# A change to a kernel

A Trainium2 kernel in raw Bass. Each change is traced through the code before it is run; then its result is given, and at the end why.

## The inputs

The reference program's inputs, by name, type and shape:

~~~text
x: float32 [4, 512, 512]
ctx_1024: float32 [4, 512, 256]
L0_attn_Wqkv_w: float32 [4096, 512]
L0_attn_Wqkv_b: float32 [4096]
L0_attn_lambda_q1: float32 [128]
L0_attn_lambda_k1: float32 [128]
L0_attn_lambda_q2: float32 [128]
L0_attn_lambda_k2: float32 [128]
L0_attn_subln_w: float32 [256]
L0_attn_out_w: float32 [512, 2048]
L0_attn_out_b: float32 [512]
L0_xattn_in_proj_w: float32 [512, 256]
L0_xattn_conv_w: float32 [512, 1, 4]
L0_xattn_conv_b: float32 [512]
L0_xattn_x_proj_w: float32 [48, 512]
L0_xattn_dt_proj_w: float32 [512, 16]
L0_xattn_dt_proj_b: float32 [512]
L0_xattn_A_log: float32 [512, 16]
L0_xattn_D: float32 [512]
L0_ffn_sw1: float32 [256, 512]
L0_ffn_swg: float32 [256, 512]
L0_ffn_sw2: float32 [512, 256]
L0_ffn_rw1: float32 [16, 256, 128]
L0_ffn_rwg: float32 [16, 256, 128]
L0_ffn_rw2: float32 [16, 128, 256]
L0_ffn_Wg: float32 [16, 512]
L0_ffn_Wdown: float32 [128, 512]
L0_ffn_Wup: float32 [512, 128]
L0_ffn_biases: float32 [16]
~~~

## The kernel

This version passes the check below. Parts that the changes do not touch are left out, as marked.

~~~python
import math
from contextlib import ExitStack
import concourse.bass as bass
from concourse import mybir
F32 = mybir.dt.float32
F32R = mybir.dt.float32r
BF16 = mybir.dt.bfloat16
ALU = mybir.AluOpType
ACT = mybir.ActivationFunctionType
AX = mybir.AxisListType
P = 128
B, T, HID = 4, 512, 512
# ... lines 13 to 28 left out
NE = 16
# ... lines 30 to 58 left out
def setup(nc, d, s):
    with ExitStack() as ctx:
        def sb(name, shape, dt=F32):
            return ctx.enter_context(nc.sbuf_tensor(name, shape, dt))
# ... lines 63 to 109 left out
def scan_inputs(nc, d, s, ctx, place, banks, ahead):
# ... lines 111 to 131 left out
    psX = banks[:, 4:8, :]
    psD = psX[0:RANK + 2 * NS, 1, :]
    names = ("in_loaded", "cols_loaded", "weights_loaded", "ctx_loaded0", "ctx_loaded1", "raw_loaded",
             "pad_zero", "inproj_done", "pad_done", "conv_step", "tanh_done", "u_done", "xdbl_ps",
             "xdbl_sb", "dt_ps", "v_done", "act_step", "guess_done", "recip_done", "z_done",
             "square_done", "poly_step", "dt_done", "dtu_done", "dtu_last", "x_hi", "x_lo", "ud_done",
             "bc_stored", "xs_stored", "y_stored", "dt_stored0", "dt_stored1", "dtu_stored0", "dtu_stored1")
    S = {n: ctx.enter_context(nc.semaphore("in_" + n)) for n in names}
    CH = KT * T // 2
    def half(buf, h):
        return buf[:, 2 * h:2 * h + 2, :]
    def sync(sp):
        def load_ctx(b):
            sp.dma_start(ctxT[:, b % 2, :, :], d["ctxT"][b].rearrange("k p t -> p k t")) \
                .then_inc(S[f"ctx_loaded{b % 2}"], 16)
        def load_raw(b):
            sp.dma_start(xraw[:, :].rearrange("p (k t) -> p k t", k=KT), d["xT"][b].rearrange("k p t -> p k t")) \
                .then_inc(S["raw_loaded"], 16)
        def store(name, b, h, buf, sem):
            sp.dma_start(d[name][b][:, 2 * h * T:2 * (h + 1) * T], half(buf, h).rearrange("p c t -> p (c t)")) \
                .then_inc(S[sem], 16)
        sp.dma_start(win[:, :, :], d["inT"].rearrange("(k p) n -> p k n", p=P)).then_inc(S["in_loaded"], 16)
        load_ctx(0)
        sp.dma_start(cols[:, :, :], d["scan_cols"]).then_inc(S["cols_loaded"], 16)
# ... lines 156 to 166 stand in the diff
                sp.wait_ge(S["xdbl_sb"], p)
                sp.dma_start(d["bc"][p - 1], xdbl[RANK:, :]).then_inc(S["bc_stored"], 16)
# ... lines 169 to 187 stand in the diff
                sp.wait_ge(S["dtu_done"], 2 * p - 1)
                store("dtu", p - 1, 0, dtu, "dtu_stored0")
                sp.wait_ge(S["dt_done"], 2 * p)
                store("dt", p - 1, 1, dt, "dt_stored1")
                if p < B:
                    sp.wait_ge(S["dtu_done"], 2 * p)
# ... lines 194 to 200 stand in the diff
            if b >= B:
                return
            if c == 0:
                pe.wait_ge(S[f"ctx_loaded{b % 2}"], 16 * (b // 2 + 1))
            if b > 0:
                pe.wait_ge(S["u_done"], 2 * (b - 1) + c // 2 + 1)
                if c == 1:
                    pe.wait_ge(S["xdbl_sb"], b)
            for k in range(2):
                mm = nc.tensor.matmul(psX[:, c, :], win[:, k, c * P:(c + 1) * P], ctxT[:, b % 2, k, :],
                                      start=k == 0, stop=k == 1)
            mm.then_inc(S["inproj_done"], 1)
        def dt_project(b, c):
            if b < 0:
                return
            pe.wait_ge(S["xdbl_sb"], b + 1)
            if b > 0:
                pe.wait_ge(S["dt_done"], 2 * (b - 1) + c // 2 + 1)
            nc.tensor.matmul(psV[:, c, :], wdt[:, c * P:(c + 1) * P], xdbl[0:RANK, :],
                             start=True, stop=True).then_inc(S["dt_ps"], 1)
# ... lines 221 to 228 stand in the diff
            dt_project(p - 1, 2)
            dt_project(p - 1, 3)
            if p < B:
                if p == 0:
                    pe.wait_ge(S["weights_loaded"], 32)
                for c in range(CT):
                    pe.wait_ge(S["u_done"], 2 * p + c // 2 + 1)
                    mm = nc.tensor.matmul(psD, wxp[:, c, :], u[:, p % 2, c, :], start=c == 0, stop=c == CT - 1)
                mm.then_inc(S["xdbl_ps"], 1)
    def scalar(act):
        step = chained(act, S["act_step"])
        def pad(b, c):
            if b < B:
                act.wait_ge(S["inproj_done"], CT * b + c + 1)
                nc.scalar.copy(xpad[:, c, TAPS - 1:], psX[:, c, :]).then_inc(S["pad_done"], 1)
        def magnitude(b, h):
            if b >= 0:
                for c in (2 * h, 2 * h + 1):
                    act.wait_ge(S["dt_ps"], CT * b + c + 1)
                    nc.scalar.activation(v[:, c, :], psV[:, c, :], ACT.Identity,
                                         bias=cols[:, c, TAPS + 1:TAPS + 2]).then_inc(S["v_done"], 1)
                act.wait_ge(S["v_done"], CT * b + 2 * h + 2)
                step(nc.scalar.activation(half(z, h), half(v, h), ACT.Abs))
        def guess(b, h):
            if b >= 0:
                step(nc.scalar.activation(half(e, h), half(z, h), ACT.Exp, scale=-1.0))
                step(nc.scalar.activation(half(z2, h), half(e, h), ACT.Ln, bias=s["two"][:, :]))
                nc.scalar.activation(half(psV, h), half(z2, h), ACT.Exp, scale=-1.0) \
                    .then_inc(S["guess_done"], 1)
        def square(b, h):
            if b >= 0:
                act.wait_ge(S["z_done"], 2 * b + h + 1)
                step(nc.scalar.activation(half(z2, h), half(z, h), ACT.Square))
                nc.scalar.activation(half(psV, h), half(z2, h), ACT.Copy, scale=ATANH[4]) \
                    .then_inc(S["square_done"], 1)
        act.wait_ge(S["cols_loaded"], 16)
        for p in range(B + 1):
            if p > 0:
                act.wait_ge(S["xdbl_ps"], p)
# ... lines 268 to 286 stand in the diff
                    act.wait_ge(S["xs_stored"], 32 * p)
                for n in range(2):
                    cut = slice(n * CH, (n + 1) * CH)
                    nc.scalar.copy(xhi[:, cut], xraw[:, cut]).then_inc(S["x_hi"], 1)
            if p < B:
                for c in range(CT):
                    act.wait_ge(S["conv_step"], 16 * p + 8 * (c // 2) + 7 + c % 2)
                    nc.scalar.activation(th[:, c, :], psX[:, c, :], ACT.Tanh).then_inc(S["tanh_done"], 1)
                nc.scalar.preload_act_table_set("natural_log_exp_and_others")
# ... lines 296 to 305 stand in the diff
                for c in range(CT):
                    nc.scalar.activation(ud[:, c, :], u[:, (p - 1) % 2, c, :], ACT.Copy,
                                         scale=s["Dcol"][:, c:c + 1]).then_inc(S["ud_done"], 1)
    def gpsimd(pool):
        def scaled(b, h):
            if b >= 0:
                pool.wait_ge(S["recip_done"], 2 * b + h + 1)
                nc.gpsimd.tensor_tensor(half(z, h), half(z2, h), half(e, h), ALU.mult) \
                    .then_inc(S["z_done"], 1)
        def drive(b, h):
            pool.wait_ge(S["dt_done"], 2 * b + h + 1)
            if b > 0:
                pool.wait_ge(S[f"dtu_stored{h}"], 16 * b)
            nc.gpsimd.tensor_tensor(half(dtu, h), half(dt, h), half(u[:, b % 2], h), ALU.mult) \
                .then_inc(S["dtu_done"], 1)
        nc.gpsimd.memset(xpad[:, :, 0:TAPS - 1], 0.0).then_inc(S["pad_zero"], 1)
        for p in range(B + 1):
            scaled(p - 1, 0)
            scaled(p - 1, 1)
            if p < B:
                for n in range(2):
                    cut = slice(n * CH, (n + 1) * CH)
                    pool.wait_ge(S["x_hi"], 2 * p + n + 1)
                    nc.gpsimd.tensor_tensor(xlo[:, cut], xraw[:, cut], xhi[:, cut].bitcast(F32), ALU.subtract) \
                        .then_inc(S["x_lo"], 1)
            if p == B:
                ahead["gpsimd"](pool, S)
# ... lines 333 to 336 left out
    def vector(dve):
# ... lines 338 to 358 left out
                                               ALU.subtract, ALU.mult).then_inc(S["recip_done"], 1)
        def silu(b, h):
            if b < B:
                dve.wait_ge(S["tanh_done"], CT * b + 2 * h + 2)
                dve.wait_ge(S["conv_step"], 16 * b + 8 * h + 8)
                if b >= 2:
                    dve.wait_ge(S["dtu_done"], 2 * (b - 2) + h + 1)
                    dve.wait_ge(S["ud_done"], CT * (b - 1))
                nc.vector.scalar_tensor_tensor(half(u[:, b % 2], h), half(th, h), 1.0, half(psX, h),
                                               ALU.add, ALU.mult).then_inc(S["u_done"], 1)
        def softplus(b, h):
            if b < 0:
                return
            dve.wait_ge(S["square_done"], 2 * b + h + 1)
            q = half(psV, h)
            for n in (3, 2, 1):
                step(nc.vector.scalar_tensor_tensor(q, q, ATANH[n], half(z2, h), ALU.add, ALU.mult))
            step(nc.vector.scalar_tensor_tensor(q, q, ATANH[0], half(z, h), ALU.add, ALU.mult))
            if b > 0:
                dve.wait_ge(S[f"dt_stored{h}"], 16 * b)
                dve.wait_ge(S["dtu_done"], 2 * (b - 1) + h + 1)
            nc.vector.scalar_tensor_tensor(half(dt, h), half(v, h), 0.0, q, ALU.max, ALU.subtract) \
                .then_inc(S["dt_done"], 1)
        dve.wait_ge(S["cols_loaded"], 16)
# ... lines 383 to 405 stand in the diff
            .then_inc(S["dtu_last"], 1)
    return S, (sync, tensor, scalar, gpsimd, vector)
Q_TILES = (1, 2, 0, 3)
IT = G * B
NU_ATT = 8 * IT
NM = 4 * IT
NPROJ = 8 * IT
AHEAD = 7
TILE_COL = (QC, QC + HD, 0, HD, 2 * HD, 3 * HD, QC + KC, QC + KC + HD)
NPIECE = B * CT * NS
NSTATE = B * NS
NDRIVE = 2 * NSTATE
NB = 2
NSTAGE = 12
def split_pairs(g):
    table = {}
    for c in range(8):
        at = 8 * (4 * g - 1) + (c - 5 if c < 6 else c - 4)
        table[at] = 12 * g + c
    return table
W_AT = {}
for _g in range(1, G):
    W_AT.update(split_pairs(_g))
VB_AT = {8 * (4 * _g - 1) + 4: _g for _g in range(1, G)}
class Place:
    def __init__(self, nc, at=None):
        self.nc, self.where, self.mark = nc, {}, None
        self.at = (nc.sbuf_base + 31) // 32 * 32 if at is None else at
# ... lines 434 to 440 left out
def attend_and_scan(nc, d, s, ctx, place, banks, early):
# ... lines 442 to 479 left out
    def proj_bank(r):
        return banks[:, 4 + r % 3 if r < AHEAD else 4, :]
# ... lines 482 to 484 left out
    names = ("bias_loaded", "bias_scaled", "subln_scaled", "one_done", "stage_loaded0", "stage_loaded1",
# ... lines 486 to 493 left out
    S = {n: ctx.enter_context(nc.semaphore(n)) for n in names}
# ... lines 495 to 504 left out
    def load_stage(sp, n):
        g, c = divmod(n, NSTAGE)
        buf = stage[:, n % 2, :]
        if n >= 2:
            sp.wait_ge(S["stage_lo"], n - 1)
        if c < 8:
            src = d["w"][g].rearrange("p (k n) -> p k n", k=KT)[:, :, TILE_COL[c]:TILE_COL[c] + HD]
            sp.dma_start(buf.rearrange("p (k n) -> p k n", k=KT), src) \
                .then_inc(S[f"stage_loaded{n % 2}"], 16)
        else:
            sp.dma_start(buf, d["ow"][g][:, (c - 8) * HID:(c - 7) * HID]) \
                .then_inc(S[f"stage_loaded{n % 2}"], 16)
# ... lines 517 to 520 left out
    def load_x(sp, it, h):
        for n in range(2):
            src = d["xs"][it % B, n].rearrange("p (k t) -> p k t", k=KT)
            sp.dma_start(f32(x[n][:, :, h * CTX:(h + 1) * CTX]), src[:, :, h * CTX:(h + 1) * CTX]) \
                .then_inc(S[("xa_loaded", "xb_loaded")[h]], 16)
    def load_half(sp, buf, name, b, h):
        sp.dma_start(half(buf, h), d[name][b][:, 2 * h * T:2 * (h + 1) * T]) \
            .then_inc(S[f"{name}_loaded{h}"], 16)
    def load_b(sp, n):
        b, r = divmod(n, NS)
        sp.dma_start(Bn[:, n % NB, :], d["bc"][b][r:r + 1, :].broadcast_to([P, T])) \
            .then_inc(S[f"b_loaded{n % NB}"], 16)
    def load_c(sp, n):
        b, r = divmod(n, NS)
        sp.dma_start(Cn[:, n % NB, :], d["bc"][b][NS + r:NS + r + 1, :].broadcast_to([P, T])) \
            .then_inc(S[f"c_loaded{n % NB}"], 16)
    def ahead_scan(sp, F):
        for h in range(2):
            sp.wait_ge(F[f"dtu_stored{h}"], 16)
            load_half(sp, dtu, "dtu", 0, h)
            sp.wait_ge(F[f"dt_stored{h}"], 16)
            load_half(sp, dt, "dt", 0, h)
        sp.wait_ge(F["bc_stored"], 16)
        for n in range(2):
            load_c(sp, n)
    def ahead_rows(sp, F):
# ... lines 547 to 557 stand in the diff
                load_vb(sp, 0)
    def sync(sp, F):
        def acc_rows(name, m):
            row = (m // TT % B * TT + Q_TILES[m % TT]) * P
            return d[name][row:row + P, :]
        def load_acc(m):
            sp.dma_start(acc[:, m % 2, :], acc_rows("x" if m < NM // G else "acc", m)) \
                .then_inc(S[f"acc_loaded{m % 2}"], 16)
# ... lines 566 to 580 stand in the diff
                early["sync"](sp, S)
            if p < NM and p % 4 == 0 and p // 4 + 1 < IT:
                sp.wait_ge(S["proj_done"], 2 * p + 7)
                load_x(sp, p // 4 + 1, 0)
                sp.wait_ge(S["proj_done"], 2 * p + 8)
                load_x(sp, p // 4 + 1, 1)
            if r == NS - 1 and b + 1 < B:
                sp.wait_ge(S["dA_done"], 64 * (b + 1) - 2)
                load_half(sp, dt, "dt", b + 1, 0)
            if 2 * p + 4 in W_AT and W_AT[2 * p + 4] % NSTAGE < 2:
                load_stage(sp, W_AT[2 * p + 4])
            if 2 * p + 5 in W_AT and W_AT[2 * p + 5] % NSTAGE < 2:
                load_stage(sp, W_AT[2 * p + 5])
            if 2 * p + 4 in VB_AT:
                load_vb(sp, VB_AT[2 * p + 4])
            if 2 * p in W_AT:
                load_stage(sp, W_AT[2 * p] + 2)
            if 1 <= p < NSTATE - 1:
                sp.wait_ge(S["gated"], 2 * p)
                load_c(sp, p + 1)
            if r == NS - 1 and b + 1 < B:
                sp.wait_ge(S["dbu_done"], 2 * NS * (b + 1))
                load_half(sp, dtu, "dtu", b + 1, 1)
                sp.wait_ge(S["dA_done"], 64 * (b + 1))
                load_half(sp, dt, "dt", b + 1, 1)
            if p >= 2:
                store_acc(p - 2)
            if p + 2 < NSTATE:
                sp.wait_ge(S["dbu_done"], 2 * p + 2)
                load_b(sp, p + 2)
            if 2 * p + 1 in W_AT:
                load_stage(sp, W_AT[2 * p + 1] + 2)
            if p % 16 == 1 and p < NM:
                load_stage(sp, NSTAGE * (p // 16) + 10)
                load_stage(sp, NSTAGE * (p // 16) + 11)
            if r == NS - 2 and b + 1 < B:
                sp.wait_ge(S["dbu_done"], 2 * NS * (b + 1) - 1)
                load_half(sp, dtu, "dtu", b + 1, 0)
            if 2 <= p < NM:
                sp.wait_ge(S[f"acc_stored{p % 2}"], 16 * (p // 2))
                load_acc(p)
# ... lines 622 to 628 stand in the diff
            if r >= AHEAD:
                pe.wait_ge(S["proj_lo"], r)
            elif r >= 3:
                pe.wait_ge(S["proj_lo"], r - 2)
            psP = proj_bank(r)
            if c < 2:
                pe.wait_ge(S[("xa_loaded", "xb_loaded")[c]], 32 * (it + 1))
            if j == 0:
                pe.wait_ge(S["stage_lo"], NSTAGE * g + (1, 1, 2, 3, 4, 5, 7, 7)[c] + 1)
            if c < 2:
                for m in range(2):
                    for k in range(KT):
                        mm = three(psP[:, m * CTX:(m + 1) * CTX], w, x,
                                   lambda a: a[:, k, TILE_COL[m]:TILE_COL[m] + HD],
                                   lambda a: a[:, k, c * CTX:(c + 1) * CTX], k == 0, k == KT - 1)
            elif c < 6:
                c0 = TILE_COL[c]
                for k in range(KT):
                    mm = three(psP[:, :], w, x, lambda a: a[:, k, c0:c0 + HD], lambda a: a[:, k, :],
                               k == 0, k == KT - 1)
            else:
                if c == 6 and j == 0:
                    pe.wait_ge(S["vb_lo"], g + 1)
                for t in range(2):
                    out = psP[:, t * E2:(t + 1) * E2]
                    t0 = (2 * (c - 6) + t) * P
                    for k in range(KT):
                        three(out, x, w, lambda a: a[:, k, t0:t0 + P], lambda a: a[:, k, QC + KC:GC],
                              k == 0, False)
                    nc.tensor.matmul(out, one[:, :], vb[0][:, :], start=False, stop=False)
                    mm = nc.tensor.matmul(out, one[:, :], vb[1][:, :], start=False, stop=True)
            mm.then_inc(S["proj_done"], 1)
# ... lines 661 to 681 left out
            it, n = divmod(m, 4)
            nk = Q_TILES[n] + 1
            if n == 0:
                pe.wait_ge(S["proj_lo"], 8 * it + 8)
            if m > 0:
                pe.wait_ge(S["head_done"], m)
            for h in range(2):
                pe.wait_ge(S["pt_lo"], 2 * m + h + 1)
                for kt in range(nk):
                    mm = three(psPV[:, h, :], pT, v, lambda a: a[:, h, kt, :],
                               lambda a: a[:, it % 2, kt, :], kt == 0, kt == nk - 1)
            mm.then_inc(S["pv_done"], 1)
        def turn_heads(m):
            pe.wait_ge(S["head_done"], m + 1)
            if m > 0:
                pe.wait_ge(S["acc_done"], m)
            for r in range(4):
                mm = nc.tensor.transpose(psO[:, r * P:(r + 1) * P],
                                         head[:, r // 2, (r % 2) * P:(r % 2 + 1) * P], s["ident"][:, :])
            mm.then_inc(S["ot_done"], 1)
        def project_out(m):
            pe.wait_ge(S["ot_lo"], m + 1)
            if m % 16 == 0:
                pe.wait_ge(S["stage_lo"], NSTAGE * (m // 16 + 1))
# ... lines 706 to 715 stand in the diff
        for p in range(NM + 2):
            if p < NM:
                scores(2 * p)
            if 1 <= p <= NM:
                turn_probs(2 * p - 1)
            if 2 * p + AHEAD < NPROJ:
                project(2 * p + AHEAD)
            if 1 <= p <= NM:
                values(p - 1)
            if p < NM:
                scores(2 * p + 1)
            if p >= 2:
                project_out(p - 2)
            if p < NM:
                turn_probs(2 * p)
            if 2 * p + 1 + AHEAD < NPROJ:
                project(2 * p + 1 + AHEAD)
            if 1 <= p <= NM:
                turn_heads(p - 1)
    def scalar(act, F, stages=None, blocks=()):
        def stage_high(n):
            g, c = divmod(n, NSTAGE)
            act.wait_ge(S[f"stage_loaded{n % 2}"], 16 * (n // 2 + 1))
            if c < 8:
# ... lines 740 to 756 left out
        def proj_high(r):
            it, c = divmod(r, 8)
            psP = proj_bank(r)
            act.wait_ge(S["proj_done"], r + 1)
            if c < 2:
                for m in range(2):
                    ins = nc.scalar.activation(kT[0][:, it % 2, m, c * CTX:(c + 1) * CTX],
                                               psP[:, m * CTX:(m + 1) * CTX], ACT.Identity,
                                               bias=bias[:, it // B, 4 + m:5 + m])
                ins.then_inc(S["proj_hi"], 1)
            elif c < 6:
                nc.scalar.activation(qT[0][:, it % 2, c - 2, :], psP[:, :], ACT.Identity,
                                     bias=bias[:, it // B, c - 2:c - 1]).then_inc(S["proj_hi"], 1)
            else:
                t = 2 * (c - 6)
                nc.scalar.copy(v[0][:, it % 2, t:t + 2, :].rearrange("p a b -> p (a b)"), psP[:, :]) \
                    .then_inc(S["proj_hi"], 1)
# ... lines 774 to 803 left out
            nc.scalar.activation(rms[:, m % 2, :], var[:, m % 2, :], ACT.Ln, scale=2.0) \
                .then_inc(S["ln_done"], 1)
            act.wait_ge(S["ln_done"], m + 1)
            nc.scalar.activation(rms[:, m % 2, :], rms[:, m % 2, :], ACT.Exp, scale=-0.5) \
                .then_inc(S["guess_done"], 1)
        def scale_heads(m):
            for h in range(2):
                act.wait_ge(S["rms_step"], 2 * m + h + 1)
                ins = nc.scalar.activation(head[:, h, :], psPV[:, h, :], ACT.Copy,
                                           scale=fac[:, m % 2, h:h + 1])
            ins.then_inc(S["head_done"], 1)
        def heads_high(m):
            act.wait_ge(S["ot_done"], m + 1)
            if m > 0:
                act.wait_ge(S["out_done"], m)
            nc.scalar.copy(hT[0][:, :, :].rearrange("p r t -> p (r t)"), psO[:, :]).then_inc(S["ot_hi"], 1)
        def decay(i):
            b, r = divmod(i, CT * NS)
            state, ct = divmod(r, CT)
            if i > 0:
                act.wait_ge(S["scan_done"], i)
            if r in (0, 2):
                act.wait_ge(S[f"dt_loaded{r // 2}"], 16 * (b + 1))
            nc.scalar.activation(dA[:, :], dt[:, ct, :], ACT.Exp,
# ... lines 828 to 836 stand in the diff
        if stages is not None:
            for n in stages:
# ... lines 839 to 852 stand in the diff
        proj_high(6)
        for p in range(NM + 2):
            if 1 <= p <= NM:
                turned_high(2 * p - 1)
            if p < NM:
                softmax(2 * p)
                decay(4 * p + 1)
            if 2 * p + AHEAD < NPROJ:
                proj_high(2 * p + AHEAD)
            if 2 * p in W_AT:
                stage_high(W_AT[2 * p])
            if 2 * p in VB_AT:
                vb_high(VB_AT[2 * p])
            if p % 16 == 2 and p < NM:
                stage_high(NSTAGE * (p // 16) + 10)
                stage_high(NSTAGE * (p // 16) + 11)
            if 1 <= p <= NM:
                squares(p - 1)
            if p < NM:
                decay(4 * p + 2)
                softmax(2 * p + 1)
            if 1 <= p <= NM:
                guess(p - 1)
            if p < NM:
                decay(4 * p + 3)
# ... lines 878 to 880 left out
            if p == 1:
                act.wait_ge(F["y_stored"], 32 * B)
                for h in range(2):
                    act.wait_ge(F[f"dt_stored{h}"], 16 * B)
# ... lines 885 to 888 left out
            if 2 * p + 1 + AHEAD < NPROJ:
                proj_high(2 * p + 1 + AHEAD)
# ... lines 891 to 896 left out
    def vector(dve, F, stages=None, blocks=()):
# ... lines 898 to 915 left out
        def proj_low(r):
            it, c = divmod(r, 8)
            psP = proj_bank(r)
            dve.wait_ge(S["proj_hi"], r + 1)
            if c < 2:
                for m in range(2):
                    hi, lo = (k_[:, it % 2, m, c * CTX:(c + 1) * CTX] for k_ in kT)
                    ins = nc.vector.scalar_tensor_tensor(lo, psP[:, m * CTX:(m + 1) * CTX],
                                                         bias[:, it // B, 4 + m:5 + m], f32(hi),
                                                         ALU.add, ALU.subtract)
                ins.then_inc(S["proj_lo"], 1)
            elif c < 6:
                hi, lo = (q_[:, it % 2, c - 2, :] for q_ in qT)
                nc.vector.scalar_tensor_tensor(lo, psP[:, :], bias[:, it // B, c - 2:c - 1], f32(hi),
                                               ALU.add, ALU.subtract).then_inc(S["proj_lo"], 1)
            else:
                t = 2 * (c - 6)
                dst = [v[n][:, it % 2, t:t + 2, :].rearrange("p a b -> p (a b)") for n in range(2)]
                nc.vector.tensor_tensor(dst[1], psP[:, :], f32(dst[0]), ALU.subtract) \
                    .then_inc(S["proj_lo"], 1)
# ... lines 936 to 976 left out
            nc.vector.tensor_tensor(hT[1][:, :, :].rearrange("p r t -> p (r t)"), psO[:, :],
                                    f32(hT[0][:, :, :].rearrange("p r t -> p (r t)")),
                                    ALU.subtract).then_inc(S["ot_lo"], 1)
        def accumulate(m):
            dve.wait_ge(S["out_done"], m + 1)
            dve.wait_ge(S[f"acc_loaded{m % 2}"], 16 * (m // 2 + 1))
            nc.vector.tensor_tensor(acc[:, m % 2, :], psO[:, :], acc[:, m % 2, :], ALU.add) \
                .then_inc(S["acc_done"], 1)
        def scan(i):
            dve.wait_ge(S["dA_done"], i + 1)
            dve.wait_ge(S["dbu_done"], i // 2 + 1)
            row = st[:, i // 2 % 4, i % 2, :]
            nc.vector.tensor_tensor_scan(row, dA[:, :], row, 0.0, ALU.mult, ALU.add) \
                .then_inc(S["scan_done"], 1)
        def start(n):
            stage_low(n)
            if n == 3:
                vb_low(0)
        if stages is not None:
            for n in stages:
                start(n)
            for r in blocks:
                if r == 0:
# ... lines 1000 to 1008 stand in the diff
            if p < NM:
                row_max(2 * p)
            if 1 <= p <= NM:
                turned_low(2 * p - 1)
            if p < NM:
                scan(4 * p)
                combine(2 * p)
            if 2 * p + AHEAD < NPROJ:
                proj_low(2 * p + AHEAD)
            if 2 * p in W_AT:
                stage_low(W_AT[2 * p])
            if 2 * p in VB_AT:
                vb_low(VB_AT[2 * p])
            if p % 16 == 2 and p < NM:
                stage_low(NSTAGE * (p // 16) + 10)
                stage_low(NSTAGE * (p // 16) + 11)
            if p < NM:
                scan(4 * p + 1)
                row_max(2 * p + 1)
            if 1 <= p <= NM:
                variance(p - 1)
            if p < NM:
                scan(4 * p + 2)
# ... lines 1032 to 1043 left out
            if p < NM:
                scan(4 * p + 3)
            if 2 * p + 1 + AHEAD < NPROJ:
                proj_low(2 * p + 1 + AHEAD)
# ... lines 1048 to 1051 left out
    def ahead_scaled(dve):
        dve.wait_ge(S["bias_loaded"], 32)
        nc.vector.tensor_scalar(subln[:, :], subln[:, :], LAMBDA_INIT - 1.0, None, ALU.mult) \
            .then_inc(S["subln_scaled"], 1)
        nc.vector.tensor_scalar(bias[:, :, 0:4], bias[:, :, 0:4], SCALE, None, ALU.mult) \
            .then_inc(S["bias_scaled"], 1)
        nc.vector.tensor_copy(one[:, :], s["ones"][0:1, :]).then_inc(S["one_done"], 1)
        dve.wait_ge(S["bias_scaled"], 1)
        dve.wait_ge(S["subln_scaled"], 1)
    def gpsimd(pool, F, first=False):
        def added(k):
            return k + 1 - 2 * (k // (2 * NS)) - min(k % (2 * NS) + 1, 2)
        def drive(k):
            state, h = divmod(k, 2)
            b, r = divmod(state, NS)
            pool.wait_ge(S[f"b_loaded{state % NB}"], 16 * (state // NB + 1))
            if r == 0:
                pool.wait_ge(S[f"dtu_loaded{h}"], 16 * (b + 1))
            if k >= 4 and (k - 4) // 2 % NS == 0:
                pool.wait_ge(S["gated"], k - 3)
            elif k >= 4:
                pool.wait_ge(S["piece_done"], added(k - 4))
            nc.gpsimd.tensor_tensor(st[:, k % 4], dtu[:, 2 * h:2 * h + 2, :],
                                    Bn[:, state % NB, :].unsqueeze(1).broadcast_to([P, 2, T]),
                                    ALU.mult).then_inc(S["dbu_done"], 1)
        if first:
            pool.wait_ge(F["z_done"], 2 * B)
            pool.wait_ge(F["dtu_done"], 2 * (B - 1))
            pool.wait_ge(F["ud_done"], CT * (B - 1))
            pool.wait_ge(F["xdbl_ps"], B)
            for k in range(3):
                drive(k)
            return
        for k in range(NDRIVE):
            state, h = divmod(k, 2)
            b, r = divmod(state, NS)
            pool.wait_ge(S["scan_done"], 2 * k + 2)
            pool.wait_ge(S[f"c_loaded{state % NB}"], 16 * (state // NB + 1))
            if r == 0:
                if b > 0:
                    pool.wait_ge(S[f"y_added{h}"], 16 * b)
                to = y[:, 2 * h:2 * h + 2, :]
            else:
                to = st[:, k % 4]
            nc.gpsimd.tensor_tensor(to, st[:, k % 4],
                                    Cn[:, state % NB, :].unsqueeze(1).broadcast_to([P, 2, T]),
                                    ALU.mult).then_inc(S["gated"], 1)
            if r > 0:
                pool.wait_ge(S["gated"], k + 1)
                nc.gpsimd.tensor_tensor(y[:, 2 * h:2 * h + 2, :], y[:, 2 * h:2 * h + 2, :],
                                        st[:, k % 4], ALU.add).then_inc(S["piece_done"], 1)
            if k + 3 < NDRIVE:
                drive(k + 3)
            if r == NS - 1:
                pool.wait_ge(S["piece_done"], added(k))
                nc.gpsimd.dma_start(d["y"][b][:, 2 * h * T:2 * (h + 1) * T], half(y, h), accum_op=ALU.add) \
# ... lines 1108 to 1114 stand in the diff
    4: (("shared", 2), ("shared", 3),),
    6: (("output", 1), ("output", 2),),
    13: (("output", 3),),
    18: (("turn", 0),),
    19: (("turn", 1),),
    21: (("turn", 2),),
    24: (("turn", 3),),
    29: (("x2T", 0), ("x2T", 1), ("x2T", 2),),
    31: (("x2T", 3),),
    33: (("gate0", 0),),
}
ACT_AT = {
    9: (("guess1", 0),),
    11: (("tanh", 0),),
    13: (("tanh", 1),),
    14: (("tanh", 2),),
    15: (("tanh", 3),),
    17: (("guess3", 0),),
    26: (("guess2", 0),),
    27: (("norm2", 0), ("norm2", 1), ("norm2", 2), ("norm2", 3), ("x2T", 0), ("x2T", 1),),
    28: (("x2T", 2),),
    30: (("x2T", 3),),
    33: (("gate0", 0),),
}
# ... lines 1139 to 1195 left out
def expert_phase(nc, d, s, ctx, place, banks):
# ... lines 1197 to 1228 left out
    rows = place.over("xl_hi", "route_rows", [NE, 2, T])
    wT, logits = rows[:, 0, :], rows[:, 1, :]
# ... lines 1231 to 1244 left out
    S = {n: ctx.enter_context(nc.semaphore("ffn_" + n)) for n in names}
# ... lines 1246 to 1248 left out
    def load_chunk(sp, n):
        before = [m for m in range(n) if SLOT[m] == SLOT[n]]
        if before:
            sp.wait_ge(S["cw_lo"], before[-1] + 1)
        elif SLOT[n] >= 3:
# ... lines 1254 to 1264 left out
    def load_x(sp, b, h):
        sp.dma_start(xw[:, 2 * h:2 * h + 2, :],
                     d["acc"].rearrange("(b t p) n -> b p t n", b=B, p=P)[b, :, 2 * h:2 * h + 2, :]) \
            .then_inc(S[f"acc_loaded{h}"], 16)
# ... lines 1269 to 1278 left out
    def prepare_pe(pe, b, kind, n):
        if kind == "turn":
            if n == 0:
                pe.wait_ge(S["yg_done"], CT * (b + 1))
            elif b > 0:
                pe.wait_ge(S["x2_added"], TT * b + n)
            elif n >= 2:
# ... lines 1286 to 1290 left out
        elif kind == "x2T":
# ... lines 1292 to 1299 left out
        elif kind == "gate0":
# ... lines 1301 to 1305 left out
        elif kind == "gate1":
# ... lines 1307 to 1316 left out
    def prepare_act(act, b, kind, n):
        if kind == "guess1":
            guess(act, b, 1)
        elif kind == "guess2":
            guess(act, b, 2)
        elif kind == "tanh":
# ... lines 1323 to 1328 left out
        elif kind == "norm2":
# ... lines 1330 to 1334 left out
        elif kind == "x2T":
            act.wait_ge(S["x2T_done"], KT * b + n + 1)
            nc.scalar.copy(x2T[0][:, n, :], x2T_bank(b, n)).then_inc(S["x2T_hi"], 1)
        elif kind == "gate0":
            act.wait_ge(S["logits_ps"], b + 1)
            nc.scalar.copy(logits, psM[0:NE, :]).then_inc(S["logits_sb"], 1)
        elif kind == "gate1":
# ... lines 1342 to 1344 left out
    def free_x(eng, b):
        if b == 1:
            eng.wait_ge(S["cw_lo"], NCH)
        elif b > 1:
# ... lines 1349 to 1354 left out
    def prepare_dve(dve, step, b, kind, n):
# ... lines 1356 to 1359 left out
        elif kind in ("var1", "var2"):
            nc.vector.tensor_scalar(var[:, :], mv[:, :, 1], EPS, None, ALU.add).then_inc(S["var_done"], 1)
        elif kind == "newton1":
            refine(dve, step, b, 1)
        elif kind == "newton2":
            refine(dve, step, b, 2)
        elif kind == "norm1":
            nc.vector.tensor_scalar(xw[:, n, :], xw[:, n, :], mv[:, n, 0:1], rstd[:, n:n + 1],
                                    ALU.subtract, ALU.mult).then_inc(S["norm_done"], 1)
        elif kind == "norm2":
# ... lines 1370 to 1373 left out
        elif kind == "gmul":
# ... lines 1375 to 1378 left out
        elif kind == "turn":
# ... lines 1380 to 1382 left out
        elif kind == "x2T":
# ... lines 1384 to 1386 left out
    def prepare_pool(pool, b, kind, n):
# ... lines 1388 to 1390 left out
        elif kind == "yx":
# ... lines 1392 to 1407 left out
    def wait_gbank(eng, *user):
        i = G_AT[user] - 2
        if i >= 0:
# ... lines 1411 to 1413 left out
            elif kind == "xl":
                eng.wait_ge(S["xl_lo"], b + 1)
            elif kind == "sh":
# ... lines 1417 to 1431 left out
    def first_loads(sp, A):
        sp.wait_ge(A["proj_done"], NPROJ)
        sp.wait_ge(A["stage_lo"], NSTAGE * G)
        load_x(sp, 0, 0)
        sp.dma_start(outb[:, :], d["out_b"].broadcast_to([P, HID])).then_inc(S["rows_loaded"], 16)
        load_x(sp, 0, 1)
# ... lines 1438 to 1443 left out
    def sync(sp, A):
        for n in range(2, EARLY + 1):
            load_chunk(sp, n)
        for b in range(B):
# ... lines 1448 to 1450 left out
            for e in range(NE):
# ... lines 1452 to 1456 left out
                if e == 2 and b + 1 < B:
                    sp.wait_ge(S["up_done"], NU * b + 2)
                    for h in range(2):
                        load_x(sp, b + 1, h)
# ... lines 1461 to 1576 left out
    def scalar(act, A):
# ... lines 1578 to 1587 left out
        def high(b, n):
# ... lines 1589 to 1592 left out
            elif n >= 5:
                act.wait_ge(S["down_done"], routed(b, n - 3) + 1)
            elif b > 0:
# ... lines 1596 to 1631 left out
        for b in range(B):
            for n in range(NU):
# ... lines 1634 to 1648 left out
                elif n > 2:
# ... lines 1650 to 1696 left out
    def vector(dve, A):
# ... lines 1698 to 1742 left out
        def end(b, kind, t):
            if kind == "x3":
                add_out(b, t)
            elif kind == "stats3":
# ... lines 1747 to 1749 left out
            elif kind == "var3":
                nc.vector.tensor_scalar(last_var[:, :], last_mv[:, :, 1], EPS, None, ALU.add) \
                    .then_inc(S["last_var"], 1)
            elif kind == "newton3":
# ... lines 1754 to 1758 left out
            elif kind == "norm3":
# ... lines 1760 to 1776 left out
        for b in range(B):
            for n in range(NU):
# ... lines 1779 to 1782 left out
                elif n == 1:
# ... lines 1784 to 1792 left out
                for kind, t in DVE_AT.get(n, ()):
                    if kind == "shared":
                        add_shared(b, t)
                    elif kind in LAST_KINDS:
                        if b > 0:
                            end(b - 1, kind, t)
                    elif b + 1 < B:
# ... lines 1800 to 1810 left out
def layer(nc, d):
    with ExitStack() as ctx:
        def sb(name, shape, dt=F32):
            return ctx.enter_context(nc.sbuf_tensor(name, shape, dt))
# ... lines 1815 to 1820 left out
        banks = ctx.enter_context(nc.psum_tensor("banks", [P, 8, T], F32))
        early, experts = expert_phase(nc, d, s, ctx, Place(nc), banks)
        place = Place(nc)
        A, ahead, attention = attend_and_scan(nc, d, s, ctx, place, banks, early)
        F, inputs = scan_inputs(nc, d, s, ctx, Place(nc, place.mark), banks, ahead)
# ... lines 1826 to 1851 left out
def lay_out(inputs):
    import numpy as np
    def rows(a, n):
# ... lines 1855 to 1860 left out
    for g in range(G):
        idx = np.r_[g * QC:(g + 1) * QC, NQ + g * KC:NQ + (g + 1) * KC, NQ + NK + g * VC:NQ + NK + (g + 1) * VC]
        ws.append(rows(wqkv[idx].T, KT).reshape(P, -1))
# ... lines 1864 to 1868 left out
    scan_cols = np.concatenate([rows(i["L0_xattn_conv_w"].reshape(CT * P, TAPS), CT),
                                rows(i["L0_xattn_conv_b"][:, None], CT), rows(i["L0_xattn_dt_proj_b"][:, None], CT)], axis=2)
    def flat(a, n):
        return rows(a, n).reshape(P, -1)
# ... lines 1873 to 1879 left out
    return {
# ... lines 1881 to 1883 left out
        "ow": np.stack([rows(ow[g * 512:(g + 1) * 512], 4).reshape(P, -1) for g in range(G)]),
# ... lines 1885 to 1910 left out
~~~

## The check

Each version is built for the chip and then run in the instruction-level simulator with its race detector on. The run must end, and the outputs must be finite and agree with the reference within bounds. A version can fail by a data race, a semaphore race, a deadlock, NaN or inf, wrong values, a read of memory that it has not written, or a refusal by the build. The simulator fills memory that was never written with NaN and refuses most reads of bytes that still belong to an earlier tile.

## Change 1, to the kernel above

~~~diff
--- before.py
+++ after.py
@@ -156,11 +156,11 @@
         sp.dma_start(wxp[:, :, :], d["xpT"].rearrange("(k p) n -> p k n", p=P)).then_inc(S["weights_loaded"], 16)
         sp.dma_start(wdt[:, :], d["dtT"]).then_inc(S["weights_loaded"], 16)
         load_raw(0)
+        ahead["sync"](sp, range(0, 2))
         load_ctx(1)
         for p in range(B + 1):
-            if p == B - 1:
-                sp.wait_ge(S["xs_stored"], 32)
-                ahead["sync"](sp, S, range(0, 2))
+            if p == 1:
+                ahead["sync"](sp, range(4, 6))
             elif p == B:
                 ahead["rows"](sp, S)
             if p > 0:
@@ -169,19 +169,17 @@
             if p + 2 < B:
                 sp.wait_ge(S["inproj_done"], CT * (p + 1))
                 load_ctx(p + 2)
+            if p == 0:
+                ahead["sync"](sp, range(2, 4))
             if p < B:
                 sp.wait_ge(S["x_lo"], 2 * (p + 1))
                 for n, buf in enumerate((xhi, xlo)):
                     sp.dma_start(d["xs"][p, n], buf[:, :].bitcast(F32)).then_inc(S["xs_stored"], 16)
             if p + 1 < B:
                 load_raw(p + 1)
-            if p == B:
-                ahead["sync"](sp, S, range(2, 4))
             if p > 0:
                 sp.wait_ge(S["dt_done"], 2 * p - 1)
                 store("dt", p - 1, 0, dt, "dt_stored0")
-                if p == B:
-                    ahead["sync"](sp, S, range(4, 6))
                 sp.wait_ge(S["ud_done"], CT * p)
                 for h in range(2):
                     store("y", p - 1, h, ud, "y_stored")
@@ -194,7 +192,10 @@
                 else:
                     sp.wait_ge(S["dtu_last"], 1)
                 store("dtu", p - 1, 1, dtu, "dtu_stored1")
-            if p == 2:
+            if p == 1:
+                ahead["sync"](sp, range(6, 8))
+                ahead["x"](sp, S)
+            elif p == 2:
                 ahead["scan"](sp, S)
     def tensor(pe):
         def project(b, c):
@@ -221,8 +222,12 @@
         pe.wait_ge(S["in_loaded"], 16)
         for p in range(B + 1):
             project(p, 0)
+            if p == B:
+                ahead["project"](pe, S, range(0, 1))
             dt_project(p - 1, 0)
             dt_project(p - 1, 1)
+            if p == B:
+                ahead["project"](pe, S, range(1, 2))
             project(p, 1)
             project(p, 2)
             project(p, 3)
@@ -268,19 +273,21 @@
                 if p > 1:
                     act.wait_ge(S["bc_stored"], 16 * (p - 1))
                 nc.scalar.copy(xdbl[:, :], psD).then_inc(S["xdbl_sb"], 1)
-            if p == B:
-                ahead["scalar"](act, S, range(0, 2), ())
             pad(p, 0)
             magnitude(p - 1, 0)
             pad(p, 1)
             guess(p - 1, 0)
+            if p == B:
+                ahead["scalar"](act, S, (), range(0, 1))
             pad(p, 2)
             pad(p, 3)
             magnitude(p - 1, 1)
             guess(p - 1, 1)
+            if p < 3:
+                ahead["scalar"](act, S, ((0, 1), (4, 5), (6, 7))[p], ())
             if p == B:
                 square(p - 1, 0)
-                ahead["scalar"](act, S, range(2, 3), range(0, 2))
+                ahead["scalar"](act, S, (), range(1, 3))
             if p < B:
                 act.wait_ge(S["raw_loaded"], 16 * (p + 1))
                 if p > 0:
@@ -296,10 +303,10 @@
             if p < B:
                 square(p - 1, 0)
             square(p - 1, 1)
-            if p == B:
-                ahead["scalar"](act, S, range(3, 4), range(2, 3))
-                ahead["scalar"](act, S, range(4, 5), range(3, 4))
-                ahead["scalar"](act, S, range(5, 6), ())
+            if p == 0:
+                ahead["scalar"](act, S, range(2, 4), ())
+            elif p == B:
+                ahead["scalar"](act, S, (), range(3, 5))
             if p > 0:
                 if p > 1:
                     act.wait_ge(S["y_stored"], 32 * (p - 1))
@@ -383,23 +390,25 @@
         step(nc.vector.tensor_scalar(cols[:, :, 0:TAPS + 1], cols[:, :, 0:TAPS + 1], 0.5, None, ALU.mult))
         dve.wait_ge(S["pad_zero"], 1)
         for p in range(B + 1):
-            if p == B:
-                ahead["vector"](dve, S, range(0, 2), ())
             convolve(p, 0)
             reciprocal(p - 1, 0)
+            if p == B:
+                ahead["vector"](dve, S, (), range(0, 1))
             convolve(p, 1)
             reciprocal(p - 1, 1)
-            if p == B:
-                ahead["vector"](dve, S, range(2, 3), range(0, 1))
+            if p == 0:
+                ahead["scaled"](dve)
+            if p < 3:
+                ahead["vector"](dve, S, ((0, 1), (4, 5), (6, 7))[p], ())
             silu(p, 0)
             silu(p, 1)
-            if p == B - 1:
-                ahead["scaled"](dve)
+            if p == 0:
+                ahead["vector"](dve, S, range(2, 4), ())
             softplus(p - 1, 0)
             if p == B:
-                ahead["vector"](dve, S, range(3, 4), range(1, 2))
+                ahead["vector"](dve, S, (), range(1, 3))
             softplus(p - 1, 1)
-        ahead["vector"](dve, S, range(4, 5), range(2, 3))
+        ahead["vector"](dve, S, (), range(3, 4))
         dve.wait_ge(S["dt_done"], 2 * B)
         dve.wait_ge(S["dtu_stored1"], 16 * (B - 1))
         nc.vector.tensor_tensor(half(dtu, 1), half(dt, 1), half(u[:, (B - 1) % 2], 1), ALU.mult) \
@@ -547,11 +556,13 @@
         sp.wait_ge(F["inproj_done"], CT * B)
         for n in range(2):
             load_b(sp, n)
-    def ahead_sync(sp, F, stages):
+    def ahead_x(sp, F):
+        sp.wait_ge(F["xs_stored"], 32)
+        for h in range(2):
+            load_x(sp, 0, h)
+    def ahead_sync(sp, stages):
         for n in stages:
             load_stage(sp, n)
-            if n < 2:
-                load_x(sp, 0, n)
             if n == 1:
                 sp.dma_start(bias[:, :, :], d["qk_bias"].rearrange("g p n -> p g n")).then_inc(S["bias_loaded"], 16)
                 sp.dma_start(subln[:, :], d["subln"]).then_inc(S["bias_loaded"], 16)
@@ -566,15 +577,13 @@
         def store_acc(m):
             sp.wait_ge(S["acc_done"], m + 1)
             sp.dma_start(acc_rows("acc", m), acc[:, m % 2, :]).then_inc(S[f"acc_stored{m % 2}"], 16)
-        load_stage(sp, 6)
-        load_stage(sp, 7)
+        for n in range(8, 10):
+            load_stage(sp, n)
         sp.wait_ge(F["y_stored"], 32 * B)
         sp.wait_ge(F["dt_stored0"], 16 * B)
         sp.wait_ge(F["dt_stored1"], 16 * B)
         load_acc(0)
         load_acc(1)
-        for n in range(8, 10):
-            load_stage(sp, n)
         for p in range(NM + 2):
             b, r = divmod(p, NS)
             if p == NM - 2:
@@ -622,7 +631,7 @@
         for h in range(2):
             sp.wait_ge(S[f"acc_stored{h}"], 16 * NM // 2)
             sp.wait_ge(S[f"y_added{h}"], 16 * B)
-    def tensor(pe, F):
+    def tensor(pe, F, blocks=None):
         def project(r):
             it, c = divmod(r, 8)
             g, j = divmod(it, B)
@@ -706,10 +715,14 @@
             for r in range(4):
                 mm = three(psO[:, :], hT, ow, lambda a: a[:, r, :], lambda a: a[:, r, :], r == 0, r == 3)
             mm.then_inc(S["out_done"], 1)
+        if blocks is not None:
+            if 0 in blocks:
+                pe.wait_ge(F["u_done"], 2 * B)
+            for r in blocks:
+                project(r)
+            return
         pe.wait_ge(S["one_done"], 1)
-        pe.wait_ge(F["u_done"], 2 * B)
-        pe.wait_ge(F["xdbl_sb"], B)
-        for r in range(AHEAD):
+        for r in range(2, AHEAD):
             project(r)
         pe.wait_ge(F["dt_done"], 2 * B)
         pe.wait_ge(F["xdbl_sb"], B)
@@ -828,9 +841,6 @@
                                  scale=s["negA"][:, ct * NS + state:ct * NS + state + 1]) \
                 .then_inc(S["dA_done"], 1)
         def start(n):
-            if n == 0:
-                act.wait_ge(S["bias_loaded"], 32)
-                act.wait_ge(S["bias_scaled"], 1)
             stage_high(n)
             if n == 3:
                 vb_high(0)
@@ -839,14 +849,13 @@
                 start(n)
             for r in blocks:
                 if r == 0:
+                    act.wait_ge(S["bias_scaled"], 1)
                     act.wait_ge(F["xs_stored"], 32 * B)
                     act.wait_ge(F["u_done"], 2 * B)
                 proj_high(r)
             return
-        for n in range(6, 8):
-            start(n)
-            proj_high(n - 2)
         decay(0)
+        proj_high(5)
         act.wait_ge(F["dt_done"], 2 * B)
         act.wait_ge(F["bc_stored"], 16 * B)
         act.wait_ge(F["dtu_last"], 1)
@@ -1000,9 +1009,8 @@
                     dve.wait_ge(F["xs_stored"], 32 * B)
                 proj_low(r)
             return
-        for n in range(5, 8):
-            start(n)
-            proj_low(n - 2)
+        for r in range(4, 6):
+            proj_low(r)
         dve.wait_ge(F["bc_stored"], 16 * B)
         proj_low(6)
         for p in range(NM + 2):
@@ -1108,7 +1116,7 @@
                     .then_inc(S[f"y_added{h}"], 16)
     def ahead_gpsimd(pool, F):
         gpsimd(pool, F, True)
-    ahead = {"sync": ahead_sync, "scan": ahead_scan, "rows": ahead_rows, "scaled": ahead_scaled, "scalar": scalar, "vector": vector, "gpsimd": ahead_gpsimd}
+    ahead = {"sync": ahead_sync, "scan": ahead_scan, "x": ahead_x, "project": tensor, "rows": ahead_rows, "scaled": ahead_scaled, "scalar": scalar, "vector": vector, "gpsimd": ahead_gpsimd}
     return S, ahead, (sync, tensor, scalar, gpsimd, vector)
 PE_AT = {
     3: (("shared", 0), ("shared", 1), ("output", 0),),
~~~

### Trace

1. The hunks in order.
 - F sync, top: `ahead["sync"](sp, range(0, 2))` goes before `load_ctx(1)`; the old block at p == B-1, with its `xs_stored` wait, goes. Stages 4, 5 load at the start of p = 1.
 - F sync, middle: stages 2, 3 load at p = 0 after `load_ctx(2)`; the two p == B calls go.
 - F sync, end: stages 6, 7 and `ahead["x"]` at the end of p = 1; `scan` stays at p = 2.
 - F tensor: blocks 0 and 1 projected at p = B (banks 4, 5).
 - F scalar: stages (0,1), (4,5), (6,7) at p = 0, 1, 2, and 2, 3 late in p = 0; blocks 0 | 1,2 | 3,4 at p = B.
 - F vector: the same stages; `scaled` at p = 0; blocks 0 | 1,2 | 3.
 - `ahead_x` split off with the `xs_stored` wait; `ahead_sync` loses F.
 - A sync: stages 8, 9 load before the `y_stored` waits; 6, 7 go.
 - A tensor: gets `blocks`; the main part runs blocks 2..6 and loses its `u_done` and first `xdbl_sb` waits.
 - A scalar: `bias_loaded` wait gone, `bias_scaled` moved to block 0; main does `decay(0)`, then block 5. A vector: main does 4, 5, 6.
 - The `ahead` table gains "x" and "project".

2. Stage slots. `load_stage` for n >= 2 waits `stage_lo` n-1; slot n % 2. Stage 2 waits 1 (stage 0 read out), 3 waits 2, 4 waits 3, 7 waits 6, 8 waits 7, 9 waits 8. Each reuse follows the last reader of its slot, since `stage_lo` n-1 counts stage n-2. The consumers run 0,1 | 2,3 | 4,5 | 6,7, so the counts name the right stages. Stage 7's `stage_loaded1` wait is 16*4 = 64, its fourth load on that parity. Sound.

3. Can p = 0 lock up? Sync queues win, ctx 0, cols, weights, raw 0, stages 0, 1, bias, subln, the v bias, ctx 1, then waits `inproj_done` 4, which PE reaches from ctx 0 and win. It then waits `stage_lo` 1 and 2. VectorE reaches these after `convolve(0, 1)` and `scaled`, whose `bias_loaded` 32 was queued with stage 1. ScalarE reaches stages 0, 1 after four pads, needing only `inproj_done`. Sync goes on to `x_lo` 2: ScalarE's x_hi copies follow stages 0, 1 and need raw 0, already queued. Stages 2, 3 on ScalarE come after the tanh row; on VectorE after `silu(0, 1)`, which wants those tanhs. No cycle.

4. p = 1 and p = 2. Sync blocks first on `stage_lo` 3 and 4, met by VectorE late in p = 0; raw 1 and xs 0 were already issued, and ctx 1 too. ScalarE wants stages 4, 5 after `guess(0, 1)`; they are queued at the head of sync's p = 1. VectorE takes them before `silu(1, 0)`. Sync's end of p = 1 waits `stage_lo` 5, 6, from the same trip. ScalarE and VectorE take 6, 7 at p = 2, after sync's p = 1 loads. The other sync waits before them (`xdbl_sb` 1, `inproj_done` 8, `x_lo` 4, `dt_done` 1 and 2, `dtu_done` 1 and 2, `ud_done` 4) all belong to work finished in p = 1, and none of that work needs stages 6 or 7. No lock.

5. Could `xs_stored` >= 32 in `ahead_x` be met by batch 1's stores while batch 0's are in flight? Batch 1's stores are issued only after `x_lo` 4; that follows `x_hi`, and ScalarE executes `act.wait_ge(S["xs_stored"], 32 * p)` with p = 1 before those copies. So the full 32 of batch 0 had landed before any later increment existed, and the d["xs"][0] reads are ordered.

6. Bias. Block 0 on ScalarE waits only `bias_scaled` 1, yet reads columns 4 and 5, which are DMA data. `ahead_scaled` waits `bias_loaded` 32 before the instruction that raises `bias_scaled`, so the order is transitive. VectorE waits both scaled counts inside `ahead_scaled`. The constant `s["ones"]` is written in unprinted setup code.

7. PSUM on PE. Block 0 goes to bank 4, which is psX 0; block 0 in `blocks` waits `u_done` 2B = 8, after the last silu read, and silu follows tanh. Block 1 goes to bank 5, which is also psD. ScalarE's final `nc.scalar.copy(xdbl[:, :], psD)` is a reader there. Between blocks 0 and 1 stands `dt_project(3, 0)`, with `pe.wait_ge(S["xdbl_sb"], b + 1)` = 4, so the copy is complete. Block 2 takes bank 6, also free at `u_done` 8. Blocks 3 to 6 wait `proj_lo` 1 to 4 for banks 4, 5, 6, 4. The removed waits are covered.

8. PE operands. Block 0 waits `xa_loaded` 32 and `stage_lo` 2, block 1 `xb_loaded` 32. Blocks 2..5 want `stage_lo` 3..6, block 6 wants 8 and `vb_lo` 1; all are produced by p = 2. The `one` operand is used only from block 6, after `one_done`.

9. Deadlock at p = B. ScalarE: guess half 0, block 0 (PE needs only `u_done` and loads), magnitude and guess half 1 (PE: dt_project 2, 3 after block 1, with `dt_done` 6), square half 0, blocks 1, 2. Block 2 is PE's first main projection, with no `proj_lo` wait. VectorE: reciprocal 0, low 0, reciprocal 1, softplus 0, lows 1, 2, softplus 1. ScalarE's square 1 follows block 2 and needs `z_done` 8, already enabled by reciprocal 1. High 3 needs `proj_lo` 1, high 4 needs 2, high 5 needs 3: all come before or beside softplus 1. High 6 on PE needs low 3, right after softplus 1. No engine waits on a later item of its own.

10. Are earlier writes to w and vb safe over memory shared with the input phase? F starts at `place.mark`; which A buffers precede the mark is left out. Stage, x and bias were already loaded by the old code at the start of p = B-1, while batch 3's buffers were still to be used, so those are apart from them. For w and vb the old position was p = B, after `xdbl_ps` 4, so that argument does not reach them. A rough count leaves room: w about 32 KiB, stage 4, x 16, beside roughly 125 for F, under 208. The stage path carries no F wait, whereas kT's path has `xs_stored` and `u_done`. This is suggestive, not proof.

11. Implicit orders lost. Formerly `decay(0)` came after high 5, which via `proj_lo` 3 followed softplus(3, 1). Now it follows high 4, hence `proj_lo` 2, which precedes softplus(3, 1). If dA lay over v, z or z2 this would race. The explicit `dt_done` 2B wait stands after `decay(0)` in both versions, so it was not what guarded dA. High 2 also now precedes square half 1; its qT target is covered by `xs_stored` 32B and `u_done` 2B if it lies over the convolution buffers. Placement is not printed for either.

12. Stages 8, 9 load before `y_stored`: only the stage slots are written. Their copies into ow are in unprinted lines, whose F waits stay at p == 1. No new write escapes there.

13. Weighing. All printed counts, banks and orders close. The riskiest new access that can be checked is block 1 into bank 5 over psD, closed by the `xdbl_sb` wait in `dt_project`. What remains is overlay placement of w, vb, dA and qT, where a data race would be the first failure. The forecast is a pass, with a race as the alternative.

Verdict before the run: it passes the check (chance of passing: 70 in 100).

### Result

The version failed with a data race.

~~~text
RaceCondition: Single-core race (core 0)
WRITE(prob_184) without proper synchronization with prior op READ(u_208) which is Pool instruction #41, but this WRITE is only synchronized with Pool instructions through #37.
Prior Instruction I-14931 :  PL TensorTensor wait:S[in_dtu_stored0]>=48 out=[dt.float32@dtu_217_set:[[2048, 128], [1, 1024]]] in=[dt.float32@dt_216_set:[[2048, 128], [1, 1024]], dt.float32@u_208_set+2048:[[4096, 128], [1, 1024]]] op=AluOpType.mult  update:S[in_dtu_done]++1
Current Instruction I-10621 : ACT Activation wait:S[max_done]>=1 out=[dt.float32@prob_184_set:[[1024, 128], [1, 256]], dt.float32@rowsum_169_set:[[16, 128], [1, 1]]] in=[dt.float32@banks_set:[[4096, 128], [1, 256]], dt.float32@negmax_168_set:[[4, 128], [1, 1]], 1, 0] func=ActivationFunctionType.Exp 
~~~

## Trying a fix

ScalarE's first softmax `Exp`, after `max_done` 1, writes prob over u. The prior Pool instruction #41 waits `dtu_stored0` 48 = 16*3, so it is `drive(3, 0)`, reading `u[:, 1]` at +2048 and raising `dtu_done` to 7. ScalarE is ordered only through Pool #37. Its `dtu_last` wait follows VectorE's multiply, which waits `dt_done` and `dtu_stored1` 48, never `dtu_done` 7. Formerly sync waited `dtu_done` 7 at p == B, then issued stages 6 and 7 in the attention phase; ScalarE read those before softmax. Loading `range(6, 8)` at p == 1 and dropping `start(6)` and `start(7)` cut that chain. Step 11 missed it. ScalarE needs `dtu_done` 2 * B - 1 before prob; placed beside `dtu_last`, it leaves the early loads and blocks alone.

~~~diff
--- before.py
+++ after.py
@@ -859,4 +859,5 @@
         act.wait_ge(F["dt_done"], 2 * B)
         act.wait_ge(F["bc_stored"], 16 * B)
+        act.wait_ge(F["dtu_done"], 2 * B - 1)
         act.wait_ge(F["dtu_last"], 1)
         proj_high(6)
~~~

The wait puts every later ScalarE write after Pool's seventh dtu product. Sync already waits for 7, so the count is reachable; Pool then needs `dt_done` 7 and loads queued earlier, nothing from ScalarE after this point, so no cycle appears. VectorE writes that follow softmax likely inherit the order through it. The remaining risk is another order that the stage 6 and 7 loads carried, perhaps for a VectorE write with unprinted placement. Chance of passing: 77 in 100.

The patched version failed with a data race.

~~~text
RaceCondition: Single-core race (core 0)
WRITE(y_sb_193) without proper synchronization with prior op READ(u_skip_215) that updates in_y_stored to 112, but this WRITE only waited on in_y_stored >= 96. The prior op is SDMA packets on HWDGE queue of SP (qSPDynamicHW) engines 0,1,2,3,4,5,6,7,8,9,10,11,12,13,14,15 (#72 on engine 0).
Prior Instruction I-327 :  SP DMACopy wait:S[in_ud_done]>=16 out=[dt.float32@scratch_y_set+786432:[[2048, 128], [1, 1024]]] in=[dt.float32@u_skip_215_set:[[2048, 128], [1, 1024]]] queue=qSPDynamicHW mode=Copy oob_is_err=True cce_op=AluOpType.bypass single_packet=False ant_dge_precooked=True  update:S[in_y_stored]+=16
[cut]
~~~

### A second try, on top of the first

The Pool race on u is gone; another loss from the same moved loads shows. The message is cut before the current instruction, likely Pool's gated product into `y`. The prior DMA stores `u_skip`, taking `y_stored` to 112 of 128; the write knows 96, ScalarE's wait at p == B. Within one ring a later write follows an earlier read. Stages 6 and 7 formerly came after every final F store on sync's queue, so `stage_loaded` also proved those reads done. They now load at p == 1; ScalarE waits `y_stored` 128 only at p == 1 of its main loop. The last `dt` and `dtu` stores lost that order too. Before `proj_high(6)` ScalarE needs `y_stored` 32 * B and both halves' `dt_stored` and `dtu_stored` 16 * B.

~~~diff
--- before.py
+++ after.py
@@ -861,4 +861,8 @@
         act.wait_ge(F["dtu_done"], 2 * B - 1)
         act.wait_ge(F["dtu_last"], 1)
+        act.wait_ge(F["y_stored"], 32 * B)
+        for h in range(2):
+            act.wait_ge(F[f"dt_stored{h}"], 16 * B)
+            act.wait_ge(F[f"dtu_stored{h}"], 16 * B)
         proj_high(6)
         for p in range(NM + 2):
~~~

Pool's first y write needs `scan_done` 2, hence `decay(1)`, which follows softmax and these waits. VectorE's loop follows `proj_low(6)`, hence `proj_high(6)`. So both inherit the finished stores. The counts close: eight y stores give 128, four per half give 64. All are issued before sync enters the attention phase, so no cycle shows. A remaining risk is a buffer written by `decay(0)` or by sync under some other lost order. Chance of passing: 82 in 100.

The patched version passed the check.

The last run confirms both races gone in the simulator; the patched version was not run on a chip. The patch cures the faults by supplying completed work, and keeps the early loads and blocks. The `dt_stored` and `dtu_stored` waits were not tested alone. The placement of `prob` and `y`, the code of `softmax` and Pool's calls of the input phase's `drive` stand in left-out lines, so the overlaps rest on the messages. That the write to `y` is Pool's product is inferred from the printed code, as the second message is cut before it. ScalarE now holds `proj_high(6)` and `softmax(0)` until the final stores land; Pool, before its first product into `y`, is a narrower place for `y_stored`.

## Why change 1 failed

Two rules decide the case. An engine that writes over another engine's operand must be ordered after that engine's last read, by its own wait or through a chain of waits. `softplus(3, 1)` waits only `dtu_done` 6, so its `dt_done` 8 never stood for Pool's seventh product.

A buffer that a DMA reads may be written once its completion is counted, or once a later DMA on the same rings has landed. The second holds because, within one ring, a later packet's write comes after an earlier packet's read. It does not hold across engines.

Before change 1, the position of `load_stage(sp, 6)` and `load_stage(sp, 7)` supplied both orders: sync had passed its `dtu_done` wait, and the last `y` stores stood ahead on its queue. `start(6)` and `start(7)` handed the orders to ScalarE before any softmax.

The Trainium skill's architecture overview calls unsynchronised access to the same memory a real hazard, so a chip could feed Pool overwritten `u` values. How often was not measured.

The trace in hindsight. Step 11 asked the right question, which implicit orders the change lost, but followed only `decay(0)` against `softplus(3, 1)` on VectorE and block 2 against square half 1. No step followed Pool's last `drive` or the last `y` stores. Steps 2 to 4 checked the early stage loads for slot reuse and deadlock, and treated a stage wait as guarding only its slot. They did not ask what else the old wait on stage 6 implied.

Step 12 looked at what the loads of stages 8 and 9 write. The `y` order had been lost earlier, with "6, 7 go" in step 1: those loads stood before sync's `y_stored` wait, yet behind the `y` stores on its queue.

Step 13's "All printed counts, banks and orders close" was therefore false. It did name a race as the alternative, but over `w`, `vb`, `dA` and `qT`. The messages report `prob` over `u` and `y` over `u_skip`, and the patched version leaves `decay(0)` before the added waits, so the order step 11 doubted there is unchanged in a version that passes.

To carry over. When DMA loads are moved earlier, list every wait their issuing queue had already passed at the old place, and every earlier DMA read that their landing proved finished. For each consumer that inherited those orders, check that its later writes over shared memory, and those of engines that follow it, are still ordered after the last reader on every engine and queue, Pool included.
